# A change to a kernel

A Trainium2 kernel in raw Bass. Each change is traced through the code before it is run; then its result is given, and at the end why.

## The inputs

From the reference program:

~~~python
kernel_name = 'mk_conv_preact_d2_conv_nchw256_r2_909901'
_drawn_inputs = setup_inputs
def setup_inputs(seed: int=0):
    np.random.seed(seed)
    _w = jnp.asarray
    def _rec_inputs():
        import jax
        import jax.numpy as jnp
        _gk = jax.random.key(seed)
        x = -0.000125 + 0.9999 * jax.random.normal(jax.random.fold_in(_gk, 1), (2, 128, 128, 128), jnp.float32)
        return x
    x = _rec_inputs()
    def _L0_conv_setup():
        import jax, jax.numpy as jnp
        import numpy as np
        DIM = 128
        NUM_HEADS = 16
        WS = 8
        key = jax.random.key(seed)
        ks = jax.random.split(key, 6)
        B, C, H, W = (2, DIM, 128, 128)
        std = 1.0 / np.sqrt(C)
        x = jax.random.normal(ks[0], (B, C, H, W), dtype=jnp.float32)
        ac_w = jax.random.normal(ks[1], (C,), dtype=jnp.float32) * std
        ac_b = jax.random.normal(ks[2], (C,), dtype=jnp.float32) * 0.01
        qkv_w = jax.random.normal(ks[3], (3 * C, C), dtype=jnp.float32) * std
        proj_w = jax.random.normal(ks[4], (C, C), dtype=jnp.float32) * std
        proj_b = jax.random.normal(ks[5], (C,), dtype=jnp.float32) * 0.01
        return {'x': x, 'ac_w': ac_w, 'ac_b': ac_b, 'qkv_w': qkv_w, 'proj_w': proj_w, 'proj_b': proj_b}
    _L0_conv_all = _L0_conv_setup()
    _L0_conv_in = {k: v for k, v in _L0_conv_all.items() if k in ('ac_w', 'ac_b', 'qkv_w', 'proj_w', 'proj_b')}
    del _L0_conv_all
    def _L1_conv_setup():
        import jax, jax.numpy as jnp
        import numpy as np
        key = jax.random.key(seed)
        k1, k2, k3 = jax.random.split(key, 3)
        B, C, H, Wd = (16, 128, 56, 56)
        inp = jax.random.normal(k1, (B, C, H, Wd), dtype=jnp.float32)
        W = jax.random.normal(k2, (C, C, 3, 3), dtype=jnp.float32) / np.sqrt(C * 9)
        bias = jax.random.uniform(k3, (C, 1, 1), dtype=jnp.float32)
        return {'inp': inp, 'W': W, 'bias': bias}
    _L1_conv_all = _L1_conv_setup()
    _L1_conv_in = {k: v for k, v in _L1_conv_all.items() if k in ('W', 'bias')}
    del _L1_conv_all
    return {'x': x, 'L0_conv_ac_w': _L0_conv_in['ac_w'], 'L0_conv_ac_b': _L0_conv_in['ac_b'], 'L0_conv_qkv_w': _L0_conv_in['qkv_w'], 'L0_conv_proj_w': _L0_conv_in['proj_w'], 'L0_conv_proj_b': _L0_conv_in['proj_b'], 'L1_conv_W': _L1_conv_in['W'], 'L1_conv_bias': _L1_conv_in['bias']}
def setup_inputs(seed=0):
    import zlib
    import numpy as np
    out = dict(_drawn_inputs(seed))
    spreads = {}
    factors = {'L0_conv_ac_b': 40.345, 'L0_conv_proj_b': 5.661}
    for name, (base, spread) in spreads.items():
        noise = np.random.default_rng([zlib.crc32(name.encode()), seed]).standard_normal(out[name].shape)
        drawn = base * np.exp(spread * noise) if base else spread * noise
        out[name] = jnp.asarray(drawn.astype(out[name].dtype))
    for name, factor in factors.items():
        out[name] = (out[name] * factor).astype(out[name].dtype)
    return out
~~~

## The kernel

This version passes the check below. Parts that the changes do not touch are left out, as marked.

~~~python
from contextlib import ExitStack
import concourse.bass as bass
from concourse import mybir
F32 = mybir.dt.float32
F16 = mybir.dt.float16
ALU = mybir.AluOpType
ACT = mybir.ActivationFunctionType
AX = mybir.AxisListType
P = 128
BATCH = 2
C = 128
SIDE = 128
PIX = SIDE * SIDE
HEADS, HD, WS = 16, 8, 8
WIN = WS * WS
GROUPS, GC = 32, 4
EPS = 1e-5
UW = 8
UT = UW * WIN
UCOL = UW * WS
ACROSS = SIDE // UCOL
UNITS = PIX // UT
HR, HG, HJ = 2, 4, 2
# ... lines 24 to 26 left out
ROWS = HJ * HD * PARTS
HROWS = HD * PARTS
HP = HEADS // 2
VC = 4 * HD
HALF = 256
BUFS = 3
# ... lines 33 to 35 left out
PAIR_MAX = 4096.0
# ... lines 37 to 39 left out
CROWS = 8
CUNITS = SIDE // CROWS
XROWS = CROWS + 1
RING = 2 * CROWS + 2
OUTS = 2
WIDE = SIDE + 2
TAPS = 9
PLANES = 4
# ... lines 48 to 55 stand in the diff
    stackd = nc.dram_tensor("stack_scratch", [BUFS, 2, P, PARTS, UT], F16, kind="Internal").ap()
    ctx = ExitStack()
    with ctx:
        def sb(name, shape, dt=F32):
            return ctx.enter_context(nc.sbuf_tensor(name, shape, dt))
        img = sb("img", [P, SIDE, SIDE])
        k_pl = sb("k_pl", [P, BUFS, HG, UT], F16)
        q_bd = sb("q_bd", [P, BUFS, HR, HG, HJ, UT], F16)
        v_ext = sb("v_ext", [P, BUFS, UW, HP // HJ, HJ + 1, VC // 2])
# ... lines 65 to 69 left out
        pw = sb("pw", [P, P])
        c_hi = sb("c_hi", [P, MATS, P], F16)
        c_lo = sb("c_lo", [P, MATS, P], F16)
        adds = sb("adds", [P, HJ, VC])
        ident = sb("ident", [P, P])
        share = sb("share", [P, P])
        vecs = sb("vecs", [P, 4])
        st = sb("st", [P, UNITS, 6])
# ... lines 78 to 81 left out
        ws = sb("ws", [P, 9])
# ... lines 83 to 87 left out
        def part(at, n):
            return work[:, at:at + n]
        probs = [part(2048 * h, 2048).rearrange("p (s t) -> p s t", s=2) for h in range(2)]
        guess = [part(4096 + HALF * h, HALF) for h in range(2)]
        o_n = part(4608, 512)
        res = part(5120, 512)
        quot = [part(5632 + 2 * HALF * h, 2 * HALF) for h in range(2)]
        scaled = [quot[h][:, 0:HALF] for h in range(2)]
        near = [quot[h][:, HALF:2 * HALF] for h in range(2)]
        ahead = [part(6656 + e * 1024, 1024) for e in range(2)]
        cx = part(8960, XROWS * WIDE).rearrange("p (r c) -> p r c", r=XROWS)
        plane = [part(i * XROWS * (SIDE // 2), XROWS * (SIDE // 2)).rearrange("p (r c) -> p r c", r=XROWS) for i in range(PLANES)]
# ... lines 100 to 111 stand in the diff
        M_B = PV_B + 1
        NORM, SIDE_NORM, SIDE_SC = 0, ST_B, 12
        names = {}
        def sem(name, per=1):
            s = ctx.enter_context(nc.semaphore(name))
            names[name] = (s, per)
            return s
        aff_done = sem("aff_done"); gpre_done = sem("gpre_done"); g32_done = sem("g32_done")
        g_hi_done = sem("g_hi_done"); g_lo_done = sem("g_lo_done")
        q_done = sem("q_done"); k_done = sem("k_done"); v_done = sem("v_done")
        q_hi_done = sem("q_hi_done"); q_lo_done = sem("q_lo_done")
        k_hi_done = sem("k_hi_done"); k_lo_done = sem("k_lo_done")
        v_out = sem("v_out", 4)
        q_sent = sem("q_sent", 32); k_sent = sem("k_sent", 32)
        q_in = sem("q_in", 64); k_in = sem("k_in", 32)
        s_done = sem("s_done", 4); max_done = sem("max_done", 4)
        mt_done = sem("mt_done"); m_hi_done = sem("m_hi_done"); m_lo_done = sem("m_lo_done")
# ... lines 129 to 135 stand in the diff
        x_hi_done = sem("x_hi_done", PLANES); x_lo_done = sem("x_lo_done", PLANES); carried = sem("carried")
        conv_done = sem("conv_done", PLANES); base_out = sem("base_out", 2); ends_out = sem("ends_out"); sums_out = sem("sums_out")
        cadd_done = sem("cadd_done", 2)
        out_done = [sem(f"out_done{e}", 16) for e in range(2)]; next_in = sem("next_in", 16); side_in = [sem(f"side_in{e}", 16) for e in range(2)]; side_done = sem("side_done", 2)
        w_in = sem("w_in"); x_in = [sem(f"x_in{i}") for i in range(LOADS)]
        pool_set = sem("pool_set"); pe_step = sem("pe_step"); act_step = sem("act_step")
# ... lines 142 to 151 stand in the diff
            eng.wait_ge(s, unit * per + (AHEAD * per + (per if k is None else k)))
        def pixels(u):
            return (u // ACROSS) * WS, (u % ACROSS) * UCOL
# ... lines 155 to 165 left out
        def iterations(b, one, late=None, at=0):
            for i in range(0 if b else -FIRST, UNITS + LAST):
                if i == at and late:
                    late()
                def live(lead):
                    d = i + lead
                    return 0 <= d < (UNITS if b or i >= UNITS else BATCH * UNITS)
                one(i, (i + b * UNITS) % BUFS, live)
# ... lines 174 to 178 left out
        def ring_rows(t):
            at = CROWS * (t % 2)
# ... lines 181 to 185 left out
        def outputs(buf, s):
            return buf.rearrange("p r (c e) -> p (r c) e", e=2)[:, :, s]
        def halves(buf):
            return buf.rearrange("p r (c e) -> p e (r c)", e=2)
        def v_heads(c, e):
            return ps[64 * e:64 * e + 64, GA, :].rearrange("p (a c k j d) -> p a c k j d", a=PAIRS, c=2, j=HJ, d=HD)[:, :, c, :, :, :]
        def v_columns(c, e, buf):
            return v_ext[64 * c:64 * c + 64, buf, e:UW:2, :, 0:HJ + 1:HJ, HD * c:HD * c + HD]
        A_SLOPE, A_OFF, A_MEAN, C_SLOPE, C_OFF, C_MINUS = 0, 1, 2, 3, 4, 5
# ... lines 195 to 211 stand in the diff
                    after(sp, lo, d)
                    to = stackd[md, which]
                    sp.dma_start(to[:, 0:2, :], qk[:, 2 * which:2 * which + 2, :]).then_inc(sent, 16)
                    sp.dma_start(to[:, 2, :], qk[:, 1 + which, :]).then_inc(sent, 16)
                def queries_in(d, md):
# ... lines 217 to 220 left out
                    for r in range(HR):
                        for j in range(HJ):
                            at = 64 * r + HROWS * j
# ... lines 224 to 231 left out
                def maxima(d, md):
                    after(sp, m_lo_done, d)
                    after(sp, st_done, d - BUFS)
                    for r in range(HR):
                        for k in range(2):
                            at = 64 * r + ROWS + k
                            sp.dma_start(q_bd[at:at + 1, md, r, :, :, :].rearrange("o g j (a t) -> o (g j a) t", a=PAIRS),
                                         m_pair[32 * r:32 * r + 32, k, :]).then_inc(m_in, 16)
                def one(i, m, live):
# ... lines 241 to 257 left out
                def side_load(k):
                    after(sp, side_done, k - 2)
                    row = side_strip(k) * CROWS
                    sp.dma_start(ahead[k % 2].rearrange("p (r c) -> p r c", r=CROWS),
                                 x[1, :, row:row + CROWS, :]).then_inc(side_in[k % 2], 16)
                def refill(t):
                    after(sp, out_done[t % 2], t // 2)
                    after(sp, next_in, t - 1)
                    sp.dma_start(img[:, t * CROWS:t * CROWS + CROWS, :],
                                 x[1, :, t * CROWS:t * CROWS + CROWS, :]).then_inc(next_in, 16)
# ... lines 268 to 270 left out
                else:
                    onward(UNITS - 1, lambda lead: True)
                iterations(b, one, late=(lambda: refill(CUNITS - 1)) if b else None, at=2)
                def conv_one(t, top, bottom):
                    n = t + b * CUNITS
                    more = b + 1 < BATCH
                    after(sp, cadd_done, n)
                    after(sp, out_done[n % 2], n // 2 - 1)
                    sp.dma_start(out[b, :, t * CROWS:t * CROWS + CROWS, :], img[:, t * CROWS:t * CROWS + CROWS, :]).then_inc(out_done[n % 2], 16)
                    if more and t:
                        refill(t - 1)
                conv_units(conv_one)
            for e in range(2):
                after(sp, out_done[e], BATCH * CUNITS // 2 - 1)
        @block.gpsimd
        def _(pool):
            g = nc.gpsimd
            g.memset(ident[:, :], 0.0).then_inc(pool_set, 1)
# ... lines 289 to 295 left out
            g.affine_select(out=ident[:, :], in_=ident[:, :], compare_op=ALU.not_equal, fill=1.0,
                            base=0, pattern=[[-1, P]], channel_multiplier=1).then_inc(pool_set, 1)
            pool.wait_ge(pool_set, 5)
            sv = share[:, :].rearrange("p (a c) -> p a c", c=GC)
            g.affine_select(out=sv, in_=sv, compare_op=ALU.is_ge, fill=0.0,
                            base=0, pattern=[[-GC, GROUPS], [0, GC]], channel_multiplier=1).then_inc(pool_set, 1)
            pool.wait_ge(pool_set, 6)
            g.affine_select(out=sv, in_=sv, compare_op=ALU.is_ge, fill=0.0,
# ... lines 304 to 312 stand in the diff
            g.memset(adds[:, :, :], 0.0).then_inc(pool_set, 1)
            pool.wait_ge(pool_set, 11)
            for j in range(HJ):
                for c in range(2):
                    at = 2 * HD * j + HD * c
                    g.memset(adds[64 * c:64 * c + 64, j, at:at + HD], 1.0).then_inc(pool_set, 1)
                    pool.wait_ge(pool_set, 12 + 2 * j + c)
            for b in range(BATCH):
                def quotient(d, h):
                    after(pool, quot_out, d, h + 1)
                    after(pool, proj_done, d - 1)
                    g.tensor_scalar(near[h], near[h], -2.0, None, ALU.add).then_inc(less_done, 1)
                    after(pool, less_done, d, h + 1)
                    g.tensor_tensor(o_n[:, HALF * h:HALF * h + HALF], near[h], scaled[h], ALU.mult).then_inc(o_done, 1)
                def weak_part(d):
                    after(pool, g_hi_done, d)
# ... lines 329 to 339 stand in the diff
                        g.tensor_tensor(here, here, res.rearrange("p (r c) -> p r c", r=WS), ALU.add).then_inc(x1_done, 1)
                    if live(-1):
                        quotient(n - 1, 0)
                iterations(b, one)
                def residual(t, n):
                    c = c_out[n % OUTS].rearrange("p r (c e) -> p (r c) e", e=2)
                    x1 = img[:, t * CROWS:t * CROWS + CROWS, :].rearrange("p r (c e) -> p (r c) e", e=2)
                    after(pool, sums_out, n)
                    if t + 3 < CUNITS:
                        after(pool, planes_done, n + 3, 2)
                    g.tensor_tensor(x1[:, :, 0], c[:, :, 0], x1[:, :, 0], ALU.add).then_inc(cadd_done, 1)
                    if t + 3 < CUNITS:
                        after(pool, planes_done, n + 3, 4)
                    g.tensor_tensor(x1[:, :, 1], x1[:, :, 1], c[:, :, 1], ALU.subtract).then_inc(cadd_done, 1)
# ... lines 354 to 360 stand in the diff
            a = nc.scalar
            for n in COUNTED:
                s, per = names[n]
                act.sem_inc(s, AHEAD * per)
            act.preload_act_table_set("natural_log_exp_and_others")
            def root(k, column, bank):
                act.wait_ge(gvar_done, k + 1)
                a.activation(sc[:, column + 5:column + 6], ps[:, bank + 1, 0:1], ACT.Ln, bias=ws[:, R_EPS:R_EPS + 1]).then_inc(log_done, 1)
                act.wait_ge(log_done, k + 1)
                a.activation(sc[:, column + 6:column + 7], sc[:, column + 5:column + 6], ACT.Exp, scale=-0.5).then_inc(root_done, 1)
            act.wait_ge(pe_step, 3)
# ... lines 372 to 377 stand in the diff
                def exps(d, p):
                    h = p // 2
                    after(act, st_done, d, p + 1)
                    after(act, pv_done, d - 1, 2 * h + 2)
                    a.activation(probs[h][:, p % 2, :], ps[:, ST_B:ST_B + 2, :].rearrange("p w t -> p (w t)"), ACT.Exp,
                                 scale=ws[:, R_EXP:R_EXP + 1]).then_inc(exp_done, 1)
# ... lines 384 to 397 left out
                def strong_queries(d):
                    after(act, q_done, d)
                    after(act, q_sent, d - 1)
                    a.copy(qk[:, 1, :], ps[:, GA, :]).then_inc(q_hi_done, 1)
                def value_copies(d):
                    if d == 0:
                        act.wait_ge(pool_set, 10)
                    after(act, v_done, d)
# ... lines 406 to 422 stand in the diff
                                     ps[:, GB, :].rearrange("p (n y x) -> p n y x", y=WS, n=UW), ACT.Identity,
                                     scale=ws[:, R_RES:R_RES + 1], bias=vecs[:, 2:3]).then_inc(res_done, 1)
# ... lines 425 to 436 left out
                    if live(1):
                        after(act, mt_done, n + 1)
                        after(act, m_in, n)
                        a.mul(m_pair[:, 0, :], ps[0:PAIRS * HEADS, M_B, 0:P], 1.0 / PAIR_MAX).then_inc(m_hi_done, 1)
                    if live(3):
                        strong_queries(n + 3)
# ... lines 443 to 455 stand in the diff
                    def normed(t, n):
                        after(act, planes_done, n - 1)
                        last = XROWS - (1 if t == CUNITS - 1 else 0)
                        r = slice(new_rows(t).start, last)
                        a.activation(cx[:, r, 1:1 + SIDE], img[:, t * CROWS + r.start:t * CROWS + r.stop, :],
                                     ACT.Identity, scale=cf[:, C_SLOPE:C_SLOPE + 1], bias=cf[:, C_OFF:C_OFF + 1]).then_inc(cx_done, 1)
# ... lines 462 to 485 left out
        def _(dve):
            v = nc.vector
            chain = [0]
            def link(ins):
# ... lines 490 to 502 stand in the diff
            for col, src, f in ((S_QKV, ws[:, 6:7], QKV_SCALE), (S_CONV, ws[:, 7:8], CONV_SCALE),
                                (R_QKV, am[:, 6:7], 1.0 / QKV_SCALE), (R_CONV, am[:, 7:8], 1.0 / CONV_SCALE)):
                link(v.tensor_scalar(ws[:, col:col + 1], src, f, None, ALU.mult))
            link(v.tensor_scalar(ws[:, 5:6], ws[:, R_QKV:R_QKV + 1], HD ** -0.5, None, ALU.mult))
            link(v.tensor_tensor(ws[:, R_EXP:R_EXP + 1], ws[:, 5:6], ws[:, R_QKV:R_QKV + 1], ALU.mult))
            link(v.tensor_scalar(ws[:, R_RES:R_RES + 1], ws[:, R_QKV:R_QKV + 1], -1.0, None, ALU.mult))
            v.tensor_scalar(raw_qkv, raw_qkv, ws[:, S_QKV:S_QKV + 1], None, ALU.mult).then_inc(scaled_done, 1)
# ... lines 510 to 535 stand in the diff
            def spread(k, column, bank):
                mean, var, gm, dev, t0 = (sc[:, column + j:column + j + 1] for j in (0, 1, 2, 3, 7))
                dve.wait_ge(gmean_done, k + 1)
                link(v.tensor_tensor(t0, mean, ps[:, bank, 0:1], ALU.subtract))
                v.scalar_tensor_tensor(out=dev, in0=t0, scalar=t0, in1=var, op0=ALU.mult, op1=ALU.add).then_inc(dev_done, 1)
# ... lines 541 to 549 left out
            def affine(k, column, gv):
                gm, r, t0, t1 = (sc[:, column + j:column + j + 1] for j in (2, 9, 7, 8))
                slope_of(k, column, gv, r)
                link(v.tensor_tensor(t0, r, vecs[:, 0:1], ALU.mult))
                v.tensor_copy(cf[:, A_MEAN:A_MEAN + 1], gm).then_inc(coef_ready, 1)
                link(v.scalar_tensor_tensor(out=t1, in0=t0, scalar=gm, in1=vecs[:, 1:2], op0=ALU.mult, op1=ALU.subtract))
                v.tensor_tensor(cf[:, A_SLOPE:A_SLOPE + 1], t0, r, ALU.mult).then_inc(coef_ready, 1)
                v.tensor_scalar(cf[:, A_OFF:A_OFF + 1], t1, r, -1.0, ALU.mult, ALU.mult).then_inc(coef_ready, 1)
# ... lines 558 to 564 stand in the diff
                def image_part(d):
                    row, col = pixels(d % UNITS)
                    if UNITS <= d < SEAM_G:
                        return ahead[row // CROWS].rearrange("p (r c) -> p r c", r=CROWS)[:, :, col:col + UCOL]
                    return img[:, row:row + WS, col:col + UCOL]
# ... lines 570 to 585 left out
                def weak_queries(d):
                    after(dve, q_hi_done, d)
                    v.tensor_tensor(qk[:, 0, :], ps[:, GA, :], qk[:, 1, :], ALU.subtract).then_inc(q_lo_done, 1)
                def weak_keys(d):
                    after(dve, k_hi_done, d)
                    v.tensor_tensor(qk[:, 3, :], ps[:, GB, :], qk[:, 2, :], ALU.subtract).then_inc(k_lo_done, 1)
                def scale(d, h):
                    after(dve, guess_done, d, h + 1)
# ... lines 594 to 599 stand in the diff
                def row_max(d, p):
                    after(dve, s_done, d, p + 1)
                    if p == 0:
                        after(dve, mt_done, d - 1)
                    v.tensor_reduce(m_all[:, 0, :, p],
                                    ps[:, S_B:S_B + 2, :].rearrange("p r (a k) -> p (r a) k", k=WIN), AX.X,
# ... lines 606 to 619 stand in the diff
                        row_max(n + 1, 3)
                    if n == SIDE_T:
                        dve.wait_ge(log_done, 2)
                        link(v.tensor_copy(sc[:, SIDE_SC + 4:SIDE_SC + 5], ps[:, SIDE_NORM + 1, 0:1]))
                        v.tensor_copy(sc[:, SIDE_SC + 3:SIDE_SC + 4], sc[:, SIDE_SC + 4:SIDE_SC + 5]).then_inc(side_read, 1)
                    if live(5) and n + 5 != SEAM_G:
                        multiplied(n + 5)
                    if live(1):
                        after(dve, m_hi_done, n + 1)
                        v.scalar_tensor_tensor(out=m_pair[:, 1, :], in0=ps[0:PAIRS * HEADS, M_B, 0:P], scalar=1.0 / PAIR_MAX,
                                               in1=m_pair[:, 0, :], op0=ALU.mult, op1=ALU.subtract).then_inc(m_lo_done, 1)
                    if live(3):
                        weak_queries(n + 3)
                        weak_keys(n + 3)
# ... lines 634 to 639 stand in the diff
                                   img[:, bass.ds(row, WS), bass.ds(col, UCOL)]).then_inc(bn_done, 1)
                    if live(5) and n + 5 != SEAM_G:
                        clamped(n + 5)
                    if live(0):
                        scale(n, 0)
# ... lines 645 to 649 left out
                    if n == SIDE_T - 1:
                        after(dve, side_done, CUNITS - 1)
                        gather(SIDE_SC, side_st)
# ... lines 653 to 659 stand in the diff
                gm = spread(2 + b, 0, NORM)
                slope_of(2 + b, 0, ps[:, NORM + 1, 0:1], slope)
                v.tensor_scalar(cf[:, C_OFF:C_OFF + 1], gm, slope, -1.0, ALU.mult, ALU.mult).then_inc(coef_ready, 1)
# ... lines 663 to 666 left out
                dve.wait_ge(pads_zero, 4 * b + 3)
                def ends(n):
# ... lines 669 to 680 stand in the diff
                    ends(n)
                    middle_sums(n)
                def conv_one(t, top, bottom):
                    n = t + b * CUNITS
# ... lines 685 to 697 left out
                    def carry(n):
                        after(dve, conv_done, n - 1)
                        after(dve, x_lo_done, n)
                        flat = x_both.rearrange("p k i r c -> p (k i) (r c)")
                        w = SIDE // 2
                        v.tensor_copy(flat[:, :, 0:2 * w], flat[:, :, (RING - 2) * w:RING * w]).then_inc(carried, 1)
                    more = b + 1 < BATCH
# ... lines 705 to 723 left out
                    if not top:
                        middle_sums(n - 1)
                    if not bottom:
                        low(2, t + 1, n + 1)
# ... lines 728 to 733 stand in the diff
                        clamped(SEAM_G)
                conv_units(conv_one)
        @block.tensor
        def _(pe):
            t_ = nc.tensor
            pe.wait_ge(pool_set, 7)
            pe.wait_ge(amax_done, 2)
            t_.transpose(ps[0:2, 0, 0:P], am[:, 0:2], ident[:, :]).then_inc(pe_step, 1)
            pe.wait_ge(diag_done, 1)
            t_.matmul(ps[:, 0, 0:2], ones[:, :], am[0:2, 4:6], start=True, stop=True).then_inc(pe_step, 1)
            pe.wait_ge(scaled_done, 1)
            for k in range(3):
                mm = t_.transpose(ps[:, 0, k * P:(k + 1) * P], raw_qkv[:, k, :], ident[:, :])
# ... lines 747 to 760 stand in the diff
            def norm_variance(k, column=0, bank=NORM):
                pe.wait_ge(dev_done, k + 1)
                t_.matmul(ps[:, bank + 1, 0:1], share[:, :], sc[:, column + 3:column + 4], start=True, stop=True).then_inc(gvar_done, 1)
            def three(o, lhs_hi, lhs_lo, rhs_hi, rhs_lo, first=True, last=True):
                t_.matmul(o, lhs_hi, rhs_hi, start=first, stop=False)
# ... lines 766 to 777 left out
            for b in range(BATCH):
# ... lines 779 to 781 left out
                def v_rows(md):
                    r_hi, r_lo = (r[:, 2, :].rearrange("p (k c x) -> p c k x", c=2, x=HJ * HD) for r in (w_hi, w_lo))
                    for a in range(PAIRS):
                        tok = slice(a * P, a * P + P)
                        l_hi, l_lo = g_hi[:, md, tok], g_lo[:, md, tok]
                        for k, (lhs, rhs) in enumerate(((l_hi, r_hi), (l_lo, r_hi), (l_hi, r_lo))):
                            mm = t_.matmul(ps[:, GA, tok], lhs, rhs, start=(k == 0), stop=(k == 2))
                    mm.then_inc(v_done, 1)
                def scores(d, md, p):
# ... lines 791 to 796 left out
                    for g in range(HG):
                        for j in range(HJ):
                            for w in range(EACH):
                                tok = slice((EACH * p + w) * WIN, (EACH * p + w + 1) * WIN)
                                at = g * P + j * WIN
                                for r in range(HR):
                                    rows = slice(64 * r, 64 * r + ROWS)
                                    mm = t_.matmul(ps[64 * w:64 * w + 64, S_B + r, at:at + WIN],
# ... lines 805 to 807 left out
                def scores_t(d, md, p):
# ... lines 809 to 811 left out
                    for w in range(EACH):
                        tok = slice((EACH * p + w) * WIN, (EACH * p + w + 1) * WIN)
                        for g in range(HG):
                            a, c = g // 2, g % 2
                            mm = t_.matmul(ps[64 * c:64 * c + 64, ST_B + w, a * 256:a * 256 + 256],
# ... lines 817 to 819 left out
                def weigh(d, md, p):
# ... lines 821 to 827 left out
                    for w in range(EACH):
                        at = (p % 2) * P + w * WIN
                        for j in range(HJ):
                            for k, col in strips:
                                col += 512 * w + WIN * j
                                mm = t_.matmul(ps[32 * k:32 * k + 32, PV_B + h, at:at + WIN],
# ... lines 834 to 836 left out
                    if p % 2:
                        for j in range(HJ):
                            for k, col in strips:
                                col += WIN * j
                                mm = t_.matmul(ps[32 * k:32 * k + 32, PV_B + h, HALF:2 * HALF], adds[:, j, :], sums_of(h, col),
# ... lines 842 to 845 left out
                def one(i, m, live):
# ... lines 847 to 910 left out
                    if i == UNITS:
                        after(pe, q_lo_done, min(n - 1 + LAST, BATCH * UNITS - 1))
                        late_spin(12)
                    if live(-1):
                        if live(3):
# ... lines 916 to 926 stand in the diff
                late_spin(18)
                def conv_one(t, top, bottom):
# ... lines 929 to 934 stand in the diff
                        after(pe, (ends_out, base_out, sums_out, ends_out)[i], n - 2)
                        for k in range(ROW_TAPS):
                            q = i * ROW_TAPS + k
                            rows = slice(CROWS * (t % 2) + k, CROWS * (t % 2) + k + CROWS)
                            mm = three(ps[:, bank, :], c_hi[:, q, :], c_lo[:, q, :], x_hi[:, i, rows, :], x_lo[:, i, rows, :],
                                       first=(k == 0), last=(k == ROW_TAPS - 1))
                        mm.then_inc(conv_done, 1)
# ... lines 942 to 961 left out
~~~

## The check

Each version is built for the chip and then run in the instruction-level simulator with its race detector on. The run must end, and the outputs must be finite and agree with the reference within bounds. A version can fail by a data race, a semaphore race, a deadlock, NaN or inf, wrong values, a read of memory that it has not written, or a refusal by the build. The simulator fills memory that was never written with NaN and refuses most reads of bytes that still belong to an earlier tile. The race detector takes semaphore waits and drains, with what follows from them, as order. Queue order serves between TensorE's matmuls and transposes, except in the row-tile case below; on another engine it does not order a compute instruction's write after an earlier compute instruction's read, whatever the distance. It also counts as data races, when nothing orders them, two engines on one PSUM bank and 32-partition quadrant, reads included; two matmuls from different row tiles of one tiling mode into one bank and quadrant; and two Pool instructions in which different Q7 cores both read or both write the same 16 partitions, the cores being counted from each operand's start partition. A wait on an engine's compute instruction covers its earlier compute instructions. Most reads of SBUF or PSUM bytes last written under another tensor's name are refused, padding included.

## Change 1, to the kernel above

~~~diff
--- before.py
+++ after.py
@@ -48,8 +48,8 @@
 ROW_TAPS = 3
 MATS = PLANES * ROW_TAPS
 LOADS = 8
+EARLY = 2
 AHEAD = 8
-W_AT = -4
 SEAM_G = UNITS + 4
 SIDE_T = 26
 def build(nc, x, ac_w, ac_b, qkv_w, proj_w, proj_b, conv_w, conv_b, out):
@@ -100,12 +100,15 @@
         x_both = part(2304, PLANES * RING * (SIDE // 2)).bitcast(F16).rearrange("p (k i r c) -> p k i r c", k=2, i=PLANES, r=RING)
         x_hi, x_lo = x_both[:, 0, :, :, :], x_both[:, 1, :, :, :]
         c_out = [part(6912 + i * 1024, 1024).rearrange("p (r c) -> p r c", r=CROWS) for i in range(OUTS)]
+        c_last = v_ext[:, :, :, :, :, :].rearrange("p b n k s y -> p (b n k s y)")[:, 0:1024].rearrange("p (r c) -> p r c", r=CROWS)
+        def result(n):
+            return c_last if n == BATCH * CUNITS - 1 else c_out[n % OUTS]
         raw_qkv = part(0, 384).rearrange("p (t c) -> p t c", t=3)
         raw_proj = part(384, 128)
         raw_conv = part(2048, C * TAPS).rearrange("p (i k) -> p i k", k=TAPS)
         mixed = part(3200, 2 * ROW_TAPS * C).rearrange("p (m k i) -> p m k i", m=2, k=ROW_TAPS)
-        outer = part(5632, ROW_TAPS * C).rearrange("p (k i) -> p k i", k=ROW_TAPS)
-        middle = part(6016, ROW_TAPS * C).rearrange("p (k i) -> p k i", k=ROW_TAPS)
+        halved = part(4608, C * TAPS).rearrange("p (i k) -> p i k", k=TAPS)
+        outer = part(5760, ROW_TAPS * C).rearrange("p (k i) -> p k i", k=ROW_TAPS)
         ones = work[0:2, 512:512 + P]
         ps = ctx.enter_context(nc.psum_tensor("ps", [P, 8, 512], F32))
         S_B, ST_B, PV_B, GA, GB = 0, 2, 4, 6, 7
@@ -129,7 +132,7 @@
         m_in = sem("m_in", 64)
         st_done = sem("st_done", 4); exp_done = sem("exp_done", 4); pv_done = sem("pv_done", 4)
         ln_done = sem("ln_done", 2); guess_done = sem("guess_done", 2)
-        quot_out = sem("quot_out", 2); less_done = sem("less_done", 2); o_done = sem("o_done", 2)
+        quot_out = sem("quot_out", 2); less_done = sem("less_done", 2); o_done = sem("o_done", 2); last_o_done = sem("last_o_done")
         proj_done = sem("proj_done"); res_done = sem("res_done"); x1_done = sem("x1_done")
         bn_done = sem("bn_done")
         cx_done = sem("cx_done"); planes_done = sem("planes_done", PLANES)
@@ -142,10 +145,10 @@
         dve_step = sem("dve_step"); coef_ready = sem("coef_ready"); pads_zero = sem("pads_zero")
         aggr_done = sem("aggr_done"); gmean_done = sem("gmean_done"); dev_done = sem("dev_done")
         gvar_done = sem("gvar_done"); log_done = sem("log_done"); root_done = sem("root_done"); side_read = sem("side_read")
-        amax_done = sem("amax_done"); diag_done = sem("diag_done"); scaled_done = sem("scaled_done"); mixed_done = sem("mixed_done"); weights_done = sem("weights_done")
+        amax_done = sem("amax_done"); diag_done = sem("diag_done"); scaled_done = sem("scaled_done"); halved_done = sem("halved_done"); outer_done = sem("outer_done"); mixed_done = sem("mixed_done"); weights_done = sem("weights_done")
         COUNTED = [n for n in names if n not in (
             "w_in pool_set pe_step act_step dve_step coef_ready pads_zero "
-            "amax_done diag_done scaled_done aggr_done gmean_done dev_done gvar_done log_done root_done side_read weights_done mixed_done".split()) and not n.startswith("x_in")]
+            "amax_done diag_done scaled_done halved_done outer_done aggr_done gmean_done dev_done gvar_done log_done root_done side_read weights_done mixed_done".split()) and not n.startswith("x_in")]
         def after(eng, s, unit, k=None):
             name = next(n for n, (h, _) in names.items() if h is s)
             per = names[name][1]
@@ -195,17 +198,21 @@
         S_QKV, S_CONV, R_QKV, R_CONV, R_EXP, R_RES, R_MINUS, R_EPS = 0, 1, 2, 3, 4, 5, 6, 8
         @block.sync
         def _(sp):
+            rows = SIDE // LOADS
+            def image_load(i):
+                sp.dma_start(img[:, rows * i:rows * i + rows, :], x[0, :, rows * i:rows * i + rows, :]).then_inc(x_in[i], 16)
+            for i in range(EARLY):
+                image_load(i)
             sp.dma_start(raw_qkv, qkv_w.rearrange("(t d) c -> d t c", t=3)).then_inc(w_in, 16)
+            sp.dma_start(raw_conv, conv_w.rearrange("o i h w -> o i (h w)")).then_inc(w_in, 16)
             for c in range(2):
                 sp.dma_start(raw_proj.rearrange("o (a j c d) -> o a j c d", j=HJ, c=2, d=HD)[:, :, :, c, :],
                              proj_w.rearrange("o (a c j d) -> o a c j d", c=2, j=HJ, d=HD)[:, :, c, :, :]).then_inc(w_in, 16)
-            sp.dma_start(raw_conv, conv_w.rearrange("o i h w -> o i (h w)")).then_inc(w_in, 16)
             for i, v in enumerate((ac_w, ac_b, proj_b)):
                 sp.dma_start(vecs[:, i:i + 1], v.rearrange("(c a) -> c a", a=1)).then_inc(w_in, 16)
             sp.dma_start(vecs[:, 3:4], conv_b.rearrange("c a b -> c (a b)")).then_inc(w_in, 16)
-            rows = SIDE // LOADS
-            for i in range(LOADS):
-                sp.dma_start(img[:, rows * i:rows * i + rows, :], x[0, :, rows * i:rows * i + rows, :]).then_inc(x_in[i], 16)
+            for i in range(EARLY, LOADS):
+                image_load(i)
             sp.wait_ge(pool_set, 9)
             for b in range(BATCH):
                 def write(which, d, md, lo, sent):
@@ -304,9 +311,15 @@
                             base=GC - 1, pattern=[[GC, GROUPS], [0, GC]], channel_multiplier=-1).then_inc(pool_set, 1)
             pool.wait_ge(pool_set, 7)
             pool.wait_ge(scaled_done, 1)
+            g.memset(k_pl[:, :, :, :], -PAIR_MAX).then_inc(pool_set, 1)
+            pool.wait_ge(pool_set, 8)
+            taps = [halved[:, :, k:TAPS:3].rearrange("p i k -> p k i") for k in range(3)]
+            pool.wait_ge(halved_done, 2)
+            g.tensor_tensor(outer, taps[0], taps[2], ALU.add).then_inc(outer_done, 1)
+            pool.wait_ge(outer_done, 1)
+            for e, op in enumerate((ALU.add, ALU.subtract)):
+                g.tensor_tensor(mixed[:, e, :, :], outer, taps[1], op).then_inc(mixed_done, 1)
             g.memset(q_bd[:, :, :, :, :, :].bitcast(F32), 0.0).then_inc(pool_set, 1)
-            pool.wait_ge(pool_set, 8)
-            g.memset(k_pl[:, :, :, :], -PAIR_MAX).then_inc(pool_set, 1)
             pool.wait_ge(pool_set, 9)
             g.memset(v_ext[:, :, :, :, :, :], 0.0).then_inc(pool_set, 1)
             pool.wait_ge(pool_set, 10)
@@ -329,11 +342,16 @@
                     g.tensor_tensor(g_lo[:, slot(d), :], gated[:, 1, :], g_hi[:, slot(d), :], ALU.subtract).then_inc(g_lo_done, 1)
                 def one(i, m, live):
                     n = i + b * UNITS
-                    if live(-2):
+                    if live(-2) and i - 2 != UNITS - 1:
                         quotient(n - 2, 1)
+                    elif live(-2):
+                        pool.sem_inc(less_done, 1)
                     if live(3) and n + 3 != SEAM_G - 1:
                         weak_part(n + 3)
-                    if live(-3):
+                    if live(-3) and i - 3 == UNITS - 1:
+                        after(pool, proj_done, n - 3)
+                        pool.sem_inc(o_done, 1)
+                    elif live(-3):
                         row, col = pixels(i - 3)
                         here = img[:, bass.ds(row, WS), bass.ds(col, UCOL)]
                         after(pool, res_done, n - 3)
@@ -354,7 +372,8 @@
                 def conv_one(t, top, bottom):
                     if top and b + 1 < BATCH:
                         weak_part(SEAM_G - 1)
-                    residual(t, t + b * CUNITS)
+                    if b + 1 < BATCH or not bottom:
+                        residual(t, t + b * CUNITS)
                 conv_units(conv_one)
         @block.scalar
         def _(act):
@@ -372,6 +391,13 @@
             a.copy(w_hi[:, :, :], ps[:, 0, 0:3 * P].rearrange("p (t d) -> p t d", t=3)).then_inc(act_step, 1)
             act.wait_ge(pe_step, 4)
             a.copy(pw[:, :], ps[:, 1, 0:P]).then_inc(act_step, 1)
+            act.wait_ge(scaled_done, 1)
+            a.activation(raw_conv, raw_conv, ACT.Identity, scale=ws[:, S_CONV:S_CONV + 1]).then_inc(halved_done, 1)
+            act.wait_ge(halved_done, 1)
+            a.mul(halved, raw_conv, 0.5).then_inc(halved_done, 1)
+            for j in range(MATS // 4):
+                act.wait_ge(pe_step, 5 + j)
+                a.copy(c_hi[:, 4 * j:4 * j + 4, :], ps[:, 2 + j, :].rearrange("p (t d) -> p t d", d=P)).then_inc(act_step, 1)
             for b in range(BATCH):
                 if b == 0:
                     root(0, 0, NORM)
@@ -406,17 +432,18 @@
                     after(act, pv_done, d - BUFS)
                     for c, e in ((0, 0), (0, 1), (1, 0), (1, 1)):
                         a.copy(v_columns(c, e, slot(d)), v_heads(c, e)).then_inc(v_out, 1)
-                def strong_weights():
-                    for j in range(MATS // 4):
-                        act.wait_ge(pe_step, 5 + j)
-                        a.copy(c_hi[:, 4 * j:4 * j + 4, :], ps[:, 2 + j, :].rearrange("p (t d) -> p t d", d=P)).then_inc(act_step, 1)
                 def one(i, m, live):
                     n = i + b * UNITS
                     if live(-1):
                         exps(n - 1, 3)
                     if live(4):
                         strong_part(n + 4)
-                    if live(-2):
+                    if live(-2) and i - 2 == UNITS - 1:
+                        row, col = pixels(UNITS - 1)
+                        here = img[:, row:row + WS, col:col + UCOL]
+                        after(act, gpre_done, n - 2)
+                        a.activation(here, here, ACT.Identity, bias=vecs[:, 2:3]).then_inc(res_done, 1)
+                    elif live(-2):
                         after(act, proj_done, n - 2)
                         after(act, x1_done, n - 3)
                         a.activation(res.rearrange("p (y n x) -> p n y x", y=WS, n=UW),
@@ -443,13 +470,14 @@
                     if live(0):
                         exps(n, 2)
                         guesses(n, 0)
-                iterations(b, one, late=None if b else strong_weights, at=W_AT + 2)
+                iterations(b, one)
                 root(2 + b, 0, NORM)
                 def bases(n):
                     after(act, conv_done, n, 2)
-                    after(act, cadd_done, n - OUTS)
+                    if n < BATCH * CUNITS - 1:
+                        after(act, cadd_done, n - OUTS)
                     for e, (col, bias) in enumerate(((R_CONV, vecs[:, 3:4]), (R_MINUS, cf[:, C_MINUS:C_MINUS + 1]))):
-                        a.activation(outputs(c_out[n % OUTS], e), ps[:, PLANES * (n % 2) + 1, :], ACT.Identity,
+                        a.activation(outputs(result(n), e), ps[:, PLANES * (n % 2) + 1, :], ACT.Identity,
                                      scale=ws[:, col:col + 1], bias=bias).then_inc(base_out, 1)
                 def conv_one(t, top, bottom):
                     n = t + b * CUNITS
@@ -490,13 +518,21 @@
                 chain[0] += 1
                 ins.then_inc(dve_step, 1)
                 dve.wait_ge(dve_step, chain[0])
+            flat = img[:, :, :].rearrange("p r c -> p (r c)")
+            def first_statistics(i):
+                dve.wait_ge(x_in[i * LOADS // UNITS], 16)
+                return v.bn_stats(st[:, i, :], flat[:, i * UT:(i + 1) * UT])
+            for i in range(EARLY * UNITS // LOADS):
+                first_statistics(i)
             dve.wait_ge(w_in, 16 * 8)
             v.tensor_reduce(am[:, 0:1], raw_qkv, AX.XY, ALU.max, apply_absolute_value=True).then_inc(amax_done, 1)
             v.tensor_reduce(am[:, 1:2], raw_conv, AX.XY, ALU.max, apply_absolute_value=True).then_inc(amax_done, 1)
+            first_statistics(EARLY * UNITS // LOADS)
             dve.wait_ge(pe_step, 1)
             link(v.tensor_reduce(am[0:2, 2:3], ps[0:2, 0, 0:P], AX.X, ALU.max))
             dve.wait_ge(pool_set, 5)
             v.tensor_scalar(am[0:2, 4:6], ident[0:2, 0:2], am[0:2, 2:3], None, ALU.mult).then_inc(diag_done, 1)
+            first_statistics(EARLY * UNITS // LOADS + 1)
             dve.wait_ge(pe_step, 2)
             link(v.tensor_scalar(am[:, 6:8], ps[:, 0, 0:2], TINY, None, ALU.max))
             link(v.reciprocal(ws[:, 6:8], am[:, 6:8]))
@@ -510,26 +546,15 @@
             v.memset(ws[:, R_EPS:R_EPS + 1], EPS)
             v.tensor_scalar(cf[:, C_MINUS:C_MINUS + 1], vecs[:, 3:4], -1.0, None, ALU.mult)
             link(v.tensor_scalar(ws[:, R_MINUS:R_MINUS + 1], ws[:, R_CONV:R_CONV + 1], -1.0, None, ALU.mult))
-            def weights():
-                taps = [raw_conv[:, :, k:TAPS:3].rearrange("p i k -> p k i") for k in range(3)]
-                link(v.tensor_scalar(raw_conv, raw_conv, ws[:, S_CONV:S_CONV + 1], None, ALU.mult))
-                v.tensor_scalar(middle, taps[1], 0.5, None, ALU.mult)
-                link(v.tensor_tensor(outer, taps[0], taps[2], ALU.add))
-                for e, op in enumerate((ALU.add, ALU.subtract)):
-                    v.scalar_tensor_tensor(out=mixed[:, e, :, :], in0=outer, scalar=0.5, in1=middle, op0=ALU.mult,
-                                           op1=op).then_inc(mixed_done, 1)
-            def weak_weights():
-                for j in range(MATS // 4):
-                    dve.wait_ge(act_step, 3 + j)
-                    v.tensor_tensor(c_lo[:, 4 * j:4 * j + 4, :], ps[:, 2 + j, :].rearrange("p (t d) -> p t d", d=P),
-                                    c_hi[:, 4 * j:4 * j + 4, :], ALU.subtract).then_inc(weights_done, 1)
-            flat = img[:, :, :].rearrange("p r c -> p (r c)")
-            for i in range(UNITS):
-                if i == 2:
+            def weak_weights(j):
+                dve.wait_ge(act_step, 3 + j)
+                v.tensor_tensor(c_lo[:, 4 * j:4 * j + 4, :], ps[:, 2 + j, :].rearrange("p (t d) -> p t d", d=P),
+                                c_hi[:, 4 * j:4 * j + 4, :], ALU.subtract).then_inc(weights_done, 1)
+            for i in range(EARLY * UNITS // LOADS + 2, UNITS):
+                if i == EARLY * UNITS // LOADS + 4:
                     dve.wait_ge(act_step, 1)
                     link(v.tensor_tensor(w_lo[:, :, :], ps[:, 0, 0:3 * P].rearrange("p (t d) -> p t d", d=P), w_hi[:, :, :], ALU.subtract))
-                dve.wait_ge(x_in[i * LOADS // UNITS], 16)
-                stats = v.bn_stats(st[:, i, :], flat[:, i * UT:(i + 1) * UT])
+                stats = first_statistics(i)
             link(stats)
             def gather(column, stats):
                 v.bn_aggr(sc[:, column:column + 2], stats[:, :, :].rearrange("p u s -> p (u s)")).then_inc(aggr_done, 1)
@@ -558,7 +583,10 @@
             for b in range(BATCH):
                 if b == 0:
                     gather(0, st)
+                    weak_weights(0)
                     spread(0, 0, NORM)
+                    weak_weights(1)
+                    weak_weights(2)
                     affine(0, 0, ps[:, NORM + 1, 0:1])
                     dve.wait_ge(coef_ready, 3)
                 pixel_order = gated[:, 0, :].rearrange("p (y c) -> p y c", y=WS)
@@ -594,6 +622,18 @@
                     after(dve, o_done, d - 1, h + 1)
                     v.tensor_tensor(quot[h].rearrange("p (s t) -> p s t", s=2), ps[:, PV_B + h, :].rearrange("p (s t) -> p s t", s=2),
                                     guess[h].unsqueeze(1).broadcast_to([P, 2, HALF]), ALU.mult).then_inc(quot_out, 1)
+                def last_quotient(d):
+                    after(dve, proj_done, d - 1)
+                    after(dve, quot_out, d)
+                    link(v.tensor_scalar(near[1], near[1], -2.0, None, ALU.add))
+                    v.tensor_tensor(o_n[:, HALF:2 * HALF], near[1], scaled[1], ALU.mult).then_inc(last_o_done, 1)
+                def last_residual(d):
+                    row, col = pixels(UNITS - 1)
+                    here = img[:, row:row + WS, col:col + UCOL]
+                    after(dve, res_done, d)
+                    after(dve, proj_done, d)
+                    v.scalar_tensor_tensor(out=here, in0=ps[:, GB, :].rearrange("p (y c) -> p y c", y=WS),
+                                           scalar=ws[:, R_RES:R_RES + 1], in1=here, op0=ALU.mult, op1=ALU.add).then_inc(x1_done, 1)
                 def side_half(k):
                     after(dve, side_in[(k // 2) % 2], k // 4)
                     v.bn_stats(side_st[:, k, :], ahead[(k // 2) % 2][:, 512 * (k % 2):512 * (k % 2) + 512]).then_inc(side_done, 1)
@@ -606,14 +646,14 @@
                                     ALU.max).then_inc(max_done, 1)
                 def one(i, m, live):
                     n = i + b * UNITS
-                    if b == 0 and i == W_AT + 3:
-                        weak_weights()
                     if live(5) and n + 5 != SEAM_G:
                         sloped(n + 5)
                     if live(1):
                         row_max(n + 1, 2)
                     if live(-1):
                         scale(n - 1, 1)
+                        if i - 1 == UNITS - 1:
+                            last_quotient(n - 1)
                     if n == SIDE_T:
                         spread(1, SIDE_SC, SIDE_NORM)
                     if live(1):
@@ -634,6 +674,8 @@
                     if live(2):
                         row_max(n + 2, 0)
                     if live(-3):
+                        if i - 3 == UNITS - 1:
+                            last_residual(n - 3)
                         row, col = pixels(i - 3)
                         after(dve, x1_done, n - 3)
                         v.bn_stats(st[:, i - 3, :],
@@ -653,7 +695,7 @@
                     if n == SIDE_T:
                         affine(1, SIDE_SC, sc[:, SIDE_SC + 4:SIDE_SC + 5])
                         dve.wait_ge(coef_ready, 6)
-                iterations(b, one, late=None if b else weights, at=W_AT)
+                iterations(b, one)
                 after(dve, bn_done, (b + 1) * UNITS - 1)
                 slope = cf[:, C_SLOPE:C_SLOPE + 1]
                 gather(0, st)
@@ -669,12 +711,12 @@
                     bank = PLANES * (n % 2)
                     after(dve, base_out, n)
                     after(dve, conv_done, n)
-                    c = halves(c_out[n % OUTS])
+                    c = halves(result(n))
                     v.scalar_tensor_tensor(out=c, in0=ps[:, bank:bank + PLANES:PLANES - 1, :], scalar=ws[:, R_CONV:R_CONV + 1], in1=c,
                                            op0=ALU.mult, op1=ALU.add).then_inc(ends_out, 1)
                 def middle_sums(n):
                     after(dve, ends_out, n)
-                    c = halves(c_out[n % OUTS])
+                    c = halves(result(n))
                     v.scalar_tensor_tensor(out=c, in0=ps[:, PLANES * (n % 2) + 2, :].unsqueeze(1).broadcast_to([P, 2, 512]),
                                            scalar=ws[:, R_CONV:R_CONV + 1], in1=c, op0=ALU.mult, op1=ALU.add).then_inc(sums_out, 1)
                 def sums(n):
@@ -728,6 +770,12 @@
                         low(3, t + 1, n + 1)
                     if bottom:
                         sums(n)
+                        if not more:
+                            after(dve, sums_out, n)
+                            c = result(n).rearrange("p r (c e) -> p r c e", e=2)
+                            x1 = img[:, t * CROWS:t * CROWS + CROWS, :].rearrange("p r (c e) -> p r c e", e=2)
+                            for e, op in enumerate((ALU.add, ALU.subtract)):
+                                v.tensor_tensor(x1[:, :, :, e], x1[:, :, :, e], c[:, :, :, e], op).then_inc(cadd_done, 1)
                     if more and t == 8:
                         sloped(SEAM_G)
                         multiplied(SEAM_G)
@@ -747,14 +795,13 @@
             mm.then_inc(pe_step, 1)
             mm = t_.transpose(ps[:, 1, 0:P], raw_proj, ident[:, :])
             mm.then_inc(pe_step, 1)
-            def turned_weights():
-                pe.wait_ge(mixed_done, 2)
-                for q in range(MATS):
-                    i, k = divmod(q, ROW_TAPS)
-                    src = mixed[:, i - 1, k, :] if i in (1, 2) else raw_conv[:, :, 3 * k + (0 if i == 0 else 2)]
-                    mm = t_.transpose(ps[:, 2 + q // 4, (q % 4) * P:(q % 4 + 1) * P], src, ident[:, :])
-                    if q % 4 == 3:
-                        mm.then_inc(pe_step, 1)
+            pe.wait_ge(mixed_done, 2)
+            for q in range(MATS):
+                i, k = divmod(q, ROW_TAPS)
+                src = mixed[:, i - 1, k, :] if i in (1, 2) else raw_conv[:, :, 3 * k + (0 if i == 0 else 2)]
+                mm = t_.transpose(ps[:, 2 + q // 4, (q % 4) * P:(q % 4 + 1) * P], src, ident[:, :])
+                if q % 4 == 3:
+                    mm.then_inc(pe_step, 1)
             def norm_mean(k, column=0, bank=NORM):
                 pe.wait_ge(aggr_done, k + 1)
                 t_.matmul(ps[:, bank, 0:1], share[:, :], sc[:, column:column + 1], start=True, stop=True).then_inc(gmean_done, 1)
@@ -916,11 +963,21 @@
                             after(pe, k_lo_done, n + 3)
                         else:
                             after(pe, res_done, n - 2)
-                        after(pe, o_done, n - 1)
-                        t_.matmul(ps[:, GB, :], pw[:, :], o_n, start=True, stop=True).then_inc(proj_done, 1)
+                        if i == UNITS:
+                            for h in range(2):
+                                if h == 0:
+                                    after(pe, o_done, n - 1, 1)
+                                else:
+                                    after(pe, last_o_done, b)
+                                to = ps[:, GB, :].rearrange("p (y n x) -> p n y x", y=WS, n=UW)[:, UW // 2 * h:UW // 2 * h + UW // 2]
+                                mm = t_.matmul(to, pw[:, :], o_n[:, HALF * h:HALF * h + HALF], start=True, stop=True)
+                            mm.then_inc(proj_done, 1)
+                        else:
+                            after(pe, o_done, n - 1)
+                            t_.matmul(ps[:, GB, :], pw[:, :], o_n, start=True, stop=True).then_inc(proj_done, 1)
                     if live(2):
                         scores(n + 2, (m + 2) % BUFS, 1)
-                iterations(b, one, late=None if b else turned_weights, at=W_AT + 2)
+                iterations(b, one)
                 late_spin(16)
                 norm_mean(2 + b)
                 norm_variance(2 + b)
@@ -929,6 +986,19 @@
                     n = t + b * CUNITS
                     for i in range(PLANES):
                         bank = PLANES * (n % 2) + i
+                        if top:
+                            after(pe, x_hi_done, n, i + 1)
+                            after(pe, (ends_out, base_out, sums_out, ends_out)[i], n - 2)
+                            for k in range(2 * ROW_TAPS):
+                                c = (c_hi, c_lo)[k // ROW_TAPS]
+                                t_.matmul(ps[:, bank, :], c[:, i * ROW_TAPS + k % ROW_TAPS, :],
+                                          x_hi[:, i, k % ROW_TAPS:k % ROW_TAPS + CROWS, :], start=(k == 0), stop=False)
+                            after(pe, x_lo_done, n, i + 1)
+                            for k in range(ROW_TAPS):
+                                mm = t_.matmul(ps[:, bank, :], c_hi[:, i * ROW_TAPS + k, :], x_lo[:, i, k:k + CROWS, :],
+                                               start=False, stop=(k == ROW_TAPS - 1))
+                            mm.then_inc(conv_done, 1)
+                            continue
                         after(pe, x_lo_done, n, i + 1)
                         if i == 0 and t and t % 2 == 0:
                             after(pe, carried, carries(b, t - 1))
~~~

### Trace

1. Inventory, in diff order.
 - `EARLY = 2` replaces `W_AT`.
 - `c_last` and `result(n)` place output unit 31 in `v_ext`; `halved` (work 4608:5760) and `outer` (5760:6144) are placed anew.
 - New semaphores: `last_o_done` (counted), `halved_done`, `outer_done` (uncounted).
 - sync: two image loads come first and the conv load moves up.
 - Pool: `k_pl` fill before `q_bd`; weight mixing; last-unit quotient and residual replaced by `sem_inc`; the last conv residual is skipped.
 - Scalar: scaling and halving, `c_hi` copies early, last-unit bias into `img`, `bases` guarded.
 - Vector: early statistics, `weak_weights(j)`, `last_quotient`, `last_residual`, final conv residual with `cadd_done`.
 - Tensor: weight transposes in the prologue, split projection at `i == UNITS`, top conv unit waits on `x_hi_done`.

2. Loads. `w_in` gets qkv, conv, two proj, three vecs and conv_b: 8 x 16 = 128, matching `wait_ge(w_in, 16 * 8)`. UNITS is 32, so trips 0..7 read `x_in[0]` and `x_in[1]`, 8 and 9 read `x_in[2]`, and the loop runs 10..31 with `w_lo` at 12. Each unit is visited once and `link(stats)` covers the rest.

3. Weight chain: is every producer waited for? Scalar waits `scaled_done`, scales `raw_conv` (`halved_done` 1), waits 1, writes `halved` (2). Both vector maxima precede `scaled_done`. Pool waits 2, writes `outer`, waits `outer_done` 1, and issues the two `mixed` writes. PE waits `mixed_done` 2, which also covers the scaled `raw_conv`. Half of tap 0 plus tap 2, plus or minus half of tap 1, is the old arithmetic. All operands are SBUF and start at partition 0, so Pool is legal and its cores keep their own partitions.

4. Counts. `pe_step` reaches 4 after proj and 5, 6, 7 after the three transpose groups, in banks 2, 3, 4. Scalar waits 5+j and raises `act_step` to 3, 4, 5; vector waits 3+j before reading the same bank, so the two readers do not collide. `pool_set` still reads 8 after one fill and 9 after the other, and sync's wait of 9 needs both.

5. Can the moved weights deadlock? Vector's `weak_weights(0)` needs `act_step` 3, and scalar gives all three before `root`. PE issues the transposes before the norm matmuls. No cycle. `weak_weights(0)` also puts the `pw` copy out of bank 1 before `dev_done`, hence before the variance matmul writes there. Later attention matmuls in banks 2 to 4 depend on vector work after these reads.

6. Last attention unit, d = 31, at i = 32. Pool makes half 0; vector makes half 1 after `proj_done` 30 and its own `quot_out`, linking between the two writes. PE waits `o_done` for one increment, then `last_o_done`. The output is written as (y n x), sliced in n; `last_residual` reads `(y c)`, the image layout. The second `start=True` clears only bits of finished columns, and nothing accumulates there.

7. Do the stand-in increments mix? `less_done` half 0 was waited by Pool itself before its `sem_inc`. `o_done`'s stand-in follows `proj_done` 31, which followed the half-0 increment. `x1_done` 31 now comes from vector, while 30 came from Pool; vector ran `after(dve, x1_done, n - 3)` for unit 30 one trip earlier, so those two are ordered. Scalar's `x1_done` wait orders the next image's Pool increments behind it.

8. `c_last`: `v_ext` holds 3*8*4*3*16 = 4608 words, so 0:1024 fits as 8 x 128. Scalar writes it through `v_ext` after `conv_done` 31, and PE's attention reads of `v_ext` precede that matmul. Every byte is written by the two `outputs` halves before `ends` reads it.

9. Top conv unit: for t = 0 the ring slice `k:k+8` equals the old one, `x_lo_done` is awaited before the `x_lo` terms, and the three products accumulate in one bank with one start. The bank-reuse wait on n - 2 is kept. The producer order of `x_hi_done` is in left-out lines.

10. `cadd_done` now has two producers in image 1. Pool's `residual(14, 30)` waits only `after(pool, sums_out, n)`, since `t + 3 < CUNITS` is false, and raises it twice. Vector raises it twice for n = 31. Is vector's pair ordered after Pool's? Sync's wait for unit 30 is 30*2 + 16 + 2 = 78; unit 31's is 80. After Pool's unit 29 the value is 76.

11. Vector's order near the end: `middle_sums(30)` raises `sums_out`, which releases Pool. Vector goes on with `sums(31)`: `ends` waits `base_out` 31 and `conv_done` 31, `middle_sums` waits `ends_out`, then `after(dve, sums_out, n)` and the two tensor_tensors. None waits on Pool. Could `base_out` 31 carry it? The guard `if n < BATCH * CUNITS - 1` drops scalar's `cadd_done` wait for n = 31, and that wait would have reached only unit 29. PE's conv 31 waits on vector and scalar semaphores of unit 29. No printed path runs from Pool's unit-30 increments to vector's unit-31 increments.

12. Consequence: with Pool slow on unit 30, 76 plus vector's two is 78, and sync's unit-30 wait opens while Pool still writes rows 112:120 of `img`. The wait can be met by either engine's increments. Contrast step 7, where `x1_done` had a vector wait between producers; here it is missing. If Pool happens to finish first, the order is still timing rather than a semaphore path.

13. Other last-unit accesses: vector's `img` rows 120:128 are read by scalar's `normed` before the planes vector itself makes, and sync's 80 needs all increments, so they close. Left-out lines of the vector and scalar conv loops could hold another wait, but none printed does. The forecast is a semaphore race on `cadd_done` between units 30 and 31, with the DMA's read of unit 30 as its data-race companion.

Verdict before the run: it fails with a semaphore race (chance of passing: 25 in 100).

### Result

The version failed with a semaphore race.

~~~text
SemaphoreRace: DVE (I-9473) increments semaphore 145:cadd_done from 78 to 79 and is not ordered after SP (I-1901)'s wait for it >= 76, which can be met by Pool (I-2979) (incremented it to 75), Pool (I-2980) (incremented it to 76) and also by Pool (I-2979) (incremented it to 75) and this update: on hardware the wait may pass after either.
~~~

## Trying a fix

Steps 10 and 11 found this: DVE (I-9473), raising `cadd_done` from 78 to 79, is vector's first increment for unit 31. SP (I-1901)'s wait for 76 is unit 29's, met by Pool (I-2979) and (I-2980). No printed path puts vector behind Pool's residuals.

~~~diff
--- before.py
+++ after.py
@@ -773,4 +773,5 @@
                         if not more:
                             after(dve, sums_out, n)
+                            after(dve, cadd_done, n - 1)
                             c = result(n).rearrange("p r (c e) -> p r c e", e=2)
                             x1 = img[:, t * CROWS:t * CROWS + CROWS, :].rearrange("p r (c e) -> p r c e", e=2)
~~~

Vector waits for 16 + 30 * 2 + 2 = 78 before raising the count to 79 and 80, so its increments follow all that sync's waits for 76 and 78 count. Only Pool can supply 78, and its `residual(14, 30)` waits for `sums_out` 30, which vector raises earlier, so no cycle is visible. The final wait for 80 is unchanged. The remaining risk is wrong values or a race that the first stop hid. Chance of passing: 88 in 100.

The patched version passed the check.

The run confirms the wait for 78: no race or wrong value is left in the simulator; the patched version was not run on a chip. "No printed path puts vector behind Pool's residuals" is too wide: scalar's wait at n = 30 puts vector behind unit 28's. The patch cures the fault but gives up overlap of vector's unit-31 adds with Pool's unit-30 residual. Untested: wait between the two adds and raise the count by 2 on the second.

## Why change 1 failed

The rule is the message's: different increments must not be able to meet one wait unless the later one is ordered after that wait or after the increments it counted. Before the change Pool was the only producer on `cadd_done` after scalar's seed, and its program order kept the increments apart.

By the code a chip could be harmed too: if Pool lags, sync could send unit 29's rows of `img` before Pool's second write (not run).

The trace in hindsight. The trace's forecast was right. Steps 10 to 12 decided it: a second producer on `cadd_done` and no path back from Pool. Step 13's "semaphore race on `cadd_done` between units 30 and 31" does not name the reported pair, which is unit 29's wait and unit 31's update. Step 12's unit-30 case is a further instance by the code, not reported; its early DMA read is not run. Step 11 set the dropped scalar wait aside because it reached only unit 29, which is the unit whose wait the message names; that wait alone would still have left unit 30 open.

Steps 9 and 13 rested partly on left-out lines. The patched version passes with the top conv unit, `c_last` and the last attention unit's changes unaltered, which settles step 9's doubt for the simulator, and the failing run's message shows that no left-out wait of step 13 closes the race.

To carry over. When a change moves some of an engine's work to another engine but keeps the old engine's counting semaphore, check for each earlier wait on it whether the new increments are ordered after that wait, or after the increments that it counted; list any dropped wait that used to tie the two engines.
